# A change to a kernel

A Trainium2 kernel in raw Bass. Each change is traced through the code before it is run; then its result is given, and at the end why.

## The inputs

The reference program's inputs, by name, type and shape:

~~~text
x: float32 [64, 64, 128]
ctx_1024: float32 [64, 64, 128]
g_xattn: float32 [1]
g_ffn: float32 [1]
L0_xattn_ln1_g: float32 [128]
L0_xattn_ln1_b: float32 [128]
L0_xattn_ln2_g: float32 [128]
L0_xattn_ln2_b: float32 [128]
L0_xattn_Wq: float32 [128, 128]
L0_xattn_Wk: float32 [128, 128]
L0_xattn_Wv: float32 [128, 128]
L0_xattn_Wfc: float32 [128, 128]
L0_ffn_Wg: float32 [128, 8]
L0_ffn_Ws1: float32 [128, 256]
L0_ffn_Ws3: float32 [128, 256]
L0_ffn_Ws2: float32 [256, 128]
L0_ffn_We1: float32 [8, 128, 256]
L0_ffn_We3: float32 [8, 128, 256]
L0_ffn_We2: float32 [8, 256, 128]
~~~

## The kernel

This version passes the check below. Parts that the changes do not touch are left out, as marked.

~~~python
from contextlib import ExitStack
import concourse.bass as bass
from concourse import mybir
ALU = mybir.AluOpType
ACT = mybir.ActivationFunctionType
AX_X = mybir.AxisListType.X
F32 = mybir.dt.float32
F32R = mybir.dt.float32r
I32 = mybir.dt.int32
P = 128
EPS = 1e-5
def gated_attention_and_experts(nc, x, ctx_in, g_xattn, g_ffn, ln1_g, ln1_b, ln2_g, ln2_b,
                                wq, wk, wv, wfc, wg, ws1, ws3, ws2, we1, we3, we2, out, w_dram):
    B, L, D = x.shape
    E, _, F = we1.shape
    HEADS = 16
    HD = D // HEADS
    SCALE = float(HD) ** -0.5
    NT = B * L // P
    HG = HEADS // 2
    CG = HG * HD
    NE = E + 1
    FH = F // P
    CH = 4
    NC = NT // CH
    CT = CH * P
    UP = 2 * F
    EW = UP + FH * D
    WALL = NE * EW
    WSL = 2 * P
    SPLITS = WALL // WSL
    WS_FROM = NT - 1 - SPLITS
    T = B * L
# ... lines 34 to 48 stand in the diff
    assert B % 2 == 0 and L == 64 and D == P and WALL % WSL == 0 and 0 < WS_FROM < 6 and T % ROWS == 0 and NT == 32
# ... lines 50 to 63 stand in the diff
        xT_hi = sb("xT_hi", [P, NC, CT], F32R)
        xT_lo = sb("xT_lo", [P, NC, CT], F32R)
        wq_sb = sb("wq_sb", [P, D])
        wk_sb = sb("wk_sb", [P, D])
# ... lines 68 to 74 left out
        ident = sb("ident", [P, P])
        head_ab = sb("head_ab", [P, 2, HG])
        head_mask = sb("head_mask", [P, HG])
        stats = sb("stats", [P, 2, 6])
        mv = sb("mv", [P, 2, 2, 2])
# ... lines 80 to 82 left out
        rstd_b = sb("rstd_b", [P, 2, 2])
        scale_in = sb("scale_in", [P, 2, 2])
        minus_half = sb("minus_half", [P, 2])
        eps = sb("eps", [P, 2])
        norm = sb("norm", [P, 2, 2, D])
# ... lines 88 to 100 left out
        mv2 = sb("mv2", [P, 2, 2])
        xT_f32 = sb("xT_f32", [P, 2, D])
        order = sb("order", [P, E])
        top1 = sb("top1", [P, NT])
# ... lines 105 to 111 stand in the diff
        place = sb("place", [P, E * GT])
        carry = sb("carry", [P, NG + 1, E])
# ... lines 114 to 147 stand in the diff
        p_x2_turn = ps[:, 6, 0:D]
        p_x2_late = ps[:, 7, 0:D]
        p_q = ps[:, 1, 0:P]
        p_v = ps[:, 1, 256:256 + 2 * CG].rearrange("p (a h d) -> p a h d", a=2, d=HD)
# ... lines 152 to 157 left out
        p_totals = ps[:, 7, 2 * D + 64:2 * D + 64 + E]
        p_logit = ps[:, 7, 2 * D:2 * D + NT * E].rearrange("p (t e) -> p t e", e=E)
        x_in = [sem(f"x_in{i}") for i in range(4)]
        c_in = [sem(f"c_in{i}") for i in range(4)]
# ... lines 162 to 203 left out
        xn2_turned = sem("xn2_turned")
        xT_lo_ready = sem("xT_lo_ready")
        w_hi_ready = sem("w_hi_ready")
        w_split = sem("w_split")
        logits_ready = sem("logits_ready")
        gate_exp = sem("gate_exp")
        route = sem("route")
        g_ready = sem("g_ready")
# ... lines 212 to 218 stand in the diff
        rows_zero = sem("rows_zero")
        tables_ready = sem("tables_ready")
        table_step = sem("table_step")
# ... lines 222 to 225 left out
        slots_ready = sem("slots_ready")
        scattered = sem("scattered")
        wbuf_in = [sem(f"wbuf{i}_in") for i in range(WBUF)]
        xrows_in = [sem(f"xrows{i}_in") for i in range(XBUF)]
        rows_turned = sem("rows_turned")
        rows_hi = sem("rows_hi")
        rows_lo = sem("rows_lo")
        low_done = sem("low_done")
        yT_ready = sem("yT_ready")
# ... lines 235 to 240 stand in the diff
        block = stack.enter_context(nc.Block())
        FIRST, LAST = -3, NT + 5
# ... lines 243 to 253 left out
        def within(i):
            return not isinstance(i, int) or 0 <= i < NT
        def reused(i, n=2):
# ... lines 257 to 266 stand in the diff
        def w_down(n, low, f):
# ... lines 268 to 274 stand in the diff
        def splits(t):
            return not isinstance(t, int) or WS_FROM <= t < WS_FROM + SPLITS
# ... lines 277 to 295 stand in the diff
                    sp.wait_ge(w_in, 64)
            blocks = xs.rearrange("(n p r) d -> n p (r d)", p=P, r=ZROWS)
            def load_slice(j):
                if j >= RING:
                    sp.wait_ge(w_split, j - RING + 1)
                e, part = divmod(j, 3)
                if part < 2:
                    src = ((we1, we3)[part][e] if e < E else (ws1, ws3)[part])
                    to = w_raw[:, j % RING, :]
                else:
                    src = (we2[e] if e < E else ws2).rearrange("(h f) d -> f h d", f=P)
# ... lines 307 to 351 stand in the diff
                sp.dma_start(ot[:, o, :], x_sb[:, o, :]).then_inc(out_done, 16)
            sp.wait_ge(out_done, 16 * NC)
        @block.gpsimd
        def _(pool):
            pool.memset(ident[:, :], 0.0).then_inc(ident_zero, 1)
# ... lines 357 to 364 left out
            pool.affine_select(out=head_ab[:, :, :], in_=head_ab[:, :, :], compare_op=ALU.is_ge, fill=0.0,
                               base=HD - 1, pattern=[[CG, 2], [HD, HG]], channel_multiplier=-1).then_inc(mask_step, 1)
            pool.wait_ge(mask_step, 3)
            pool.tensor_tensor(head_mask[:, :], head_ab[:, 0, :], head_ab[:, 1, :], ALU.add).then_inc(mask_ready, 1)
            pool.wait_ge(mask_ready, 1)
            pool.iota(order[:, :], [[-1, E]], base=E, channel_multiplier=0,
                      allow_small_or_imprecise_dtypes=True).then_inc(consts_ready, 1)
            pool.memset(minus_half[:, :], -0.5)
            pool.memset(eps[:, :], EPS).then_inc(scale_step, 1)
# ... lines 374 to 385 stand in the diff
                                   pattern=[[-1, P]], channel_multiplier=1)
                pool.affine_select(out=earlier[:, :, :], in_=earlier[:, :, :], compare_op=ALU.is_ge, fill=0.0, base=-1,
                                   pattern=[[1, E], [-1, E]], channel_multiplier=0)
                for n, t in begins.items():
# ... lines 390 to 398 stand in the diff
                    pool.wait_ge(rows_zero, 16 * (XALL // (P * ZROWS)))
                for k in range(2):
                    pool.indirect_dma_start(out=xs, out_offset=bass.IndirectOffsetOnAxis(pos[:, k, i:i + 1], 0),
                                            in_=c_sb[:, i, :], in_offset=None).then_inc(scattered, 16)
            def variance_late(i, b):
                pool.wait_ge(aggr2_done, i + 1)
                pool.tensor_tensor(var_b_eps[:, 1:2], mv2[:, b, 1:2], eps[:, 0:1], ALU.add).then_inc(var2_done, 1)
# ... lines 406 to 411 left out
            def step(t, b):
# ... lines 413 to 460 left out
                if splits(t):
                    pool.wait_ge(w_hi_ready, t - WS_FROM + 1)
                    s = w_slice(t)
                    pool.tensor_tensor(w_lo[:, s], w_raw[:, (t - WS_FROM) % RING, :], w_hi[:, s].bitcast(F32),
                                       ALU.subtract).then_inc(w_split, 1)
                i = t - 3
                if isinstance(t, int) and t >= NT and within(i):
                    variance_late(i, m)
# ... lines 469 to 504 stand in the diff
                act.dma_start(t[:, :], src).then_inc(w_in, 16)
            for k, src in enumerate((ln1_g, ln1_b, ln2_g, ln2_b)):
# ... lines 507 to 512 left out
            def gate_exponentials(g):
                t0, t1 = GROUPS[g]
                if g > 0:
                    act.wait_ge(pos_ready, g)
                act.wait_ge(logits_ready, t1)
                act.activation(by_tile(gate_tmp[:, 0, 0:(t1 - t0) * E]), p_logit[:, t0:t1, :], ACT.Exp,
                               scale=-1.0).then_inc(gate_exp, 1)
# ... lines 520 to 587 left out
            def silu(n):
                for f in range(FH):
                    act.wait_ge(g_ready, n * FH + f + 1)
                    if n > 0:
                        act.wait_ge(h_done, (n - 1) * FH + f + 1)
                    else:
                        act.wait_ge(o_ready, NT)
                    act.activation(act_g[:, f, :], ps[:, up_bank(f, 0), :], ACT.Silu).then_inc(silu_done, 1)
            def high(n):
                for f in range(FH):
                    act.wait_ge(h_done, n * FH + f + 1)
                    if n >= 2:
# ... lines 600 to 607 stand in the diff
                if n >= 2:
                    act.wait_ge(y_turned, n - 1)
                act.activation(yT[:, n % 2, :], ps[:, 4 + n % 2, :], ACT.Copy).then_inc(yT_ready, 1)
            def unit(n):
# ... lines 612 to 626 stand in the diff
            dve.wait_ge(v_static, 1)
# ... lines 628 to 630 left out
            def then(instruction):
                count[0] += 1
                instruction.then_inc(route, 1)
                dve.wait_ge(route, count[0])
            def routing(g, part):
# ... lines 636 to 649 left out
                if part == 0:
                    if g == 0:
                        then(dve.tensor_scalar(gate3[:, :], gate[:, 1:2], 1.0 / 3.0, None, ALU.mult))
                        dve.wait_ge(tables_ready, 1)
                        dve.wait_ge(consts_ready, 2)
                    dve.wait_ge(gate_exp, g + 1)
                    then(dve.tensor_scalar(gt, gt, 1.0, None, ALU.add))
                    then(dve.reciprocal(gt, gt))
                    then(dve.tensor_reduce(top1[:, tiles], gt, AX_X, ALU.max))
# ... lines 659 to 664 stand in the diff
                    pick(gt2, top2[:, tiles], pick2)
                if part == 4:
# ... lines 667 to 673 left out
            def places(g):
                t0, t1 = GROUPS[g]
                tiles, m = slice(t0, t1), t1 - t0
                pick1, pick2, key = (by_tile(gate_tmp[:, k, 0:m * E]) for k in (2, 3, 4))
                at = place[:, 0:E * m].rearrange("p (e t) -> p e t", e=E)
                dve.wait_ge(ranked, g + 1)
                then(dve.tensor_tensor(at, p_rank[:, 0:E * m].rearrange("p (e t) -> p e t", e=E),
                                       region[:, :].unsqueeze(2).broadcast_to([P, E, m]), ALU.add))
                at = place[:, 0:E * m].rearrange("p (e t) -> p t e", e=E)
                then(dve.tensor_tensor(key, at, pick1, ALU.mult))
                then(dve.tensor_reduce(rank[:, tiles], key, AX_X, ALU.add))
                dve.tensor_copy(pos[:, 0, tiles], rank[:, tiles])
                then(dve.tensor_tensor(key, at, pick2, ALU.mult))
                then(dve.tensor_reduce(share[:, tiles], key, AX_X, ALU.add))
                dve.tensor_copy(pos[:, 1, tiles], share[:, tiles]).then_inc(pos_ready, 1)
            def shares():
# ... lines 690 to 722 stand in the diff
            def step(t, b):
                m = 1 - b
                for g, last in enumerate(COUNT_STEP):
# ... lines 726 to 753 left out
                if within(i):
                    dve.bn_stats(stats2[:, :], x_sb[:, i, :]).then_inc(stats2_done, 1)
                i = t + 3
                if within(i):
                    for k in range(4):
# ... lines 759 to 765 stand in the diff
                i = t - 4
                if within(i):
                    if within(t + 2):
# ... lines 769 to 781 stand in the diff
                                             op0=ALU.mult, op1=ALU.add).then_inc(x2_ready, 1)
# ... lines 783 to 800 left out
                if within(i):
# ... lines 802 to 804 left out
                    for s in range(2):
                        r = slice(L * s, L * s + L)
                        last = dve.tensor_tensor(
# ... lines 808 to 810 left out
                    last.then_inc(attn_ready, 1)
            def hidden(n):
                for f in range(FH):
# ... lines 814 to 879 stand in the diff
            combine()
        @block.tensor
        def _(pe):
            pe.wait_ge(consts_ready, 1)
            pe.wait_ge(w_in, 64)
            def count_before(g):
                t0, t1 = GROUPS[g]
                m = (t1 - t0) * E
                pe.wait_ge(counted, g + 1)
                pe.matmul(p_rank[:, 0:m], not_before[:, :], chosen[:, 0:m], start=True, stop=False)
                pe.matmul(p_rank[:, 0:m], ones[:, :], so_far[:, 0:m], start=False, stop=False)
                pe.matmul(p_rank[:, 0:m].rearrange("p (e t) -> p e t", e=E), ones[:, :],
                          carry[:, g, :].unsqueeze(2).broadcast_to([P, E, t1 - t0]), start=False,
                          stop=True).then_inc(ranked, 1)
            def step(t, b):
# ... lines 895 to 914 left out
                if within(t):
                    for g in range(2):
                        for s in range(2):
                            c = slice(CG * g, CG * g + CG)
                            o = slice(L * s, L * s + L)
                            last = pe.matmul(ps[o, 2 + g, :], qT[c, b, o],
                                             k_mask[c, b, s, :, :].rearrange("p h k -> p (h k)"), start=True, stop=True)
                    last.then_inc(s_ready, 1)
                if within(t - 3) or within(t - 6):
                    pe.wait_ge(x2_ready, min(t - 2, NT) if isinstance(t, int) else t - 2)
# ... lines 925 to 930 stand in the diff
                if within(i):
# ... lines 932 to 970 left out
                if within(i):
                    pe.wait_ge(xn2_ready, i + 1)
                    if not within(t + 1) and reused(i, 1):
# ... lines 974 to 980 stand in the diff
                    pe.wait_ge(probT_done, i * 2 + 2)
                    if reused(i, 1):
                        pe.wait_ge(attn_ready, i)
                    for hp in range(NHP):
                        last = pe.matmul(p_o[:, hp, :, :].rearrange("p b v -> p (b v)"), probT[:, m, hp, :],
                                         v_mov[:, m, hp, :, :].rearrange("p b v -> p (b v)"), start=True, stop=True)
                    last.then_inc(o_ready, 1)
            def up_half(n, f):
                c = x_chunk(n)
                for which, done in ((1, u_ready), (0, g_ready)):
                    if n > 0:
                        pe.wait_ge(h_done if which else silu_done, (n - 1) * FH + f + 1)
                    o = ps[:, up_bank(f, which), :]
                    pe.matmul(o, w_up(n, False, which, f), xT_hi[:, c, :], start=True, stop=False)
# ... lines 995 to 1014 stand in the diff
                    hi = h_hi[:, m, f, :]
                    pe.matmul(o, w_down(n, False, f), hi, start=f == 0, stop=False)
                    pe.matmul(o, w_down(n, True, f), hi, start=False, stop=False)
# ... lines 1018 to 1031 stand in the diff
                if n == 0:
                    pe.wait_ge(xT_f32_ready, NT - 3)
                else:
                    pe.wait_ge(y_taken, n)
                for k in range(CH):
                    last = pe.transpose(ps[:, 6, k * P:(k + 1) * P], yT[:, n % 2, k * P:(k + 1) * P], ident[:, :])
                last.then_inc(y_turned, 1)
            def first():
                pe.wait_ge(xT_f32_ready, NT - 4)
                up_half(0, 1)
            def unit(n):
                if n == TAIL_UNIT + 1:
# ... lines 1044 to 1057 stand in the diff
_INS = ['x', 'ctx_1024', 'g_xattn', 'g_ffn', 'L0_xattn_ln1_g', 'L0_xattn_ln1_b', 'L0_xattn_ln2_g', 'L0_xattn_ln2_b',
        'L0_xattn_Wq', 'L0_xattn_Wk', 'L0_xattn_Wv', 'L0_xattn_Wfc', 'L0_ffn_Wg', 'L0_ffn_Ws1', 'L0_ffn_Ws3',
        'L0_ffn_Ws2', 'L0_ffn_We1', 'L0_ffn_We3', 'L0_ffn_We2']
_OUTS = [((64, 64, 128), 'float32')]
# ... lines 1062 to 1078 left out
    got = tuple(r.results[0][f"out_{i}_dram"] for i in range(len(_OUTS)))
    return got[0]
~~~

## The check

Each version is built for the chip and then run in the instruction-level simulator with its race detector on. The run must end, and the outputs must be finite and agree with the reference within bounds. A version can fail by a data race, a semaphore race, a deadlock, NaN or inf, wrong values, a read of memory that it has not written, or a refusal by the build. The simulator fills memory that was never written with NaN and refuses most reads of bytes that still belong to an earlier tile.

## Change 1, to the kernel above

~~~diff
--- before.py
+++ after.py
@@ -34,15 +34,19 @@
     ROWS = CT
     SLOTS = (2 * T + E * (ROWS - 1)) // ROWS
     JMAX = T // ROWS
-    XROWS = (E - 1) * T + SLOTS * ROWS
-    ZROWS = 16
+    DYN = SLOTS - E
+    XROWS = (E - 1) * T + (DYN + 1) * ROWS
+    XW = D + 2
+    ZROWS = 8
+    YROWS = 2 * T + P * ZROWS
     XALL = -(-XROWS // (P * ZROWS)) * P * ZROWS
     WBUF = 3
     RING = 6
     XBUF = 4
     SHARED = NC
+    BEFORE = 6
     UNITS = SHARED + SLOTS
-    GROUPS = [(0, 16), (16, 24), (24, 32)]
+    GROUPS = [(0, 8), (8, 16), (16, 24), (24, 28), (28, 32)]
     NG = len(GROUPS)
     VW = 2 * HD + 2
     NHP = HEADS // 2
@@ -50,14 +54,15 @@
     xt = x.rearrange("(t b) l d -> (b l) t d", b=2)
     ct = ctx_in.rearrange("(t b) l d -> (b l) t d", b=2)
     ot = out.rearrange("(t b) l d -> (b l) t d", b=2)
-    xs = nc.dram_tensor("expert_rows", (XALL, D), F32).ap()
+    xs = nc.dram_tensor("expert_rows", (XALL, XW), F32).ap()
+    ys = nc.dram_tensor("token_sums", (YROWS, D), F32).ap()
     with ExitStack() as stack:
         def sb(name, shape, dt=F32):
             return stack.enter_context(nc.sbuf_tensor(name, shape, dt))
         def sem(name):
             return stack.enter_context(nc.semaphore(name))
         x_sb = sb("x_sb", [P, NT, D])
-        c_sb = sb("c_sb", [P, NT, D])
+        c_sb = sb("c_sb", [P, NT, XW])
         w_raw = sb("w_raw", [P, RING, WSL])
         w_hi = sb("w_hi", [P, WALL], F32R)
         w_lo = sb("w_lo", [P, WALL], F32R)
@@ -105,7 +110,7 @@
         top2 = sb("top2", [P, NT])
         rank = sb("rank", [P, NT])
         share = sb("share", [P, NT])
-        GT = 16
+        GT = max(z - a for a, z in GROUPS)
         gate_tmp = sb("gate_tmp", [P, 5, GT * E])
         chosen = sb("chosen", [P, E * GT])
         so_far = sb("so_far", [P, E * GT])
@@ -114,34 +119,38 @@
         pos = sb("pos", [P, 2, NT], I32)
         ones = sb("ones", [P, P])
         not_before = sb("not_before", [P, P])
-        begins = {n: sb(f"begins{n}", [P, E * n]) for n in (8, 16)}
+        zeros = sb("zeros", [P, ZROWS * XW])
+        begins = {n: sb(f"begins{n}", [P, E * n]) for n in (4, 8)}
         region = sb("region", [P, E])
-        steps512 = sb("steps512", [P, JMAX])
+        steps512 = sb("steps512", [P, JMAX - 1])
         earlier = sb("earlier", [P, E, E])
-        slot_id = sb("slot_id", [P, SLOTS])
-        slot_less = sb("slot_less", [P, SLOTS])
-        cmp_j = sb("cmp_j", [P, E, JMAX])
+        slot_id = sb("slot_id", [P, DYN])
+        slot_less = sb("slot_less", [P, DYN])
+        cmp_j = sb("cmp_j", [P, E, JMAX - 1])
         cmp_e = sb("cmp_e", [P, E, E])
-        cmp_s = sb("cmp_s", [P, SLOTS, E])
+        cmp_s = sb("cmp_s", [P, DYN, E])
         n_slots = sb("n_slots", [P, E])
         slot_from = sb("slot_from", [P, E])
-        slot_e = sb("slot_e", [P, SLOTS])
-        slot_c = sb("slot_c", [P, SLOTS])
-        slot_w = sb("slot_w", [P, SLOTS], I32)
-        slot_row = sb("slot_row", [P, SLOTS], I32)
+        slot_e = sb("slot_e", [P, DYN])
+        slot_c = sb("slot_c", [P, DYN])
+        slot_at = sb("slot_at", [P, DYN])
+        slot_w = sb("slot_w", [P, DYN], I32)
+        slot_row = sb("slot_row", [P, DYN], I32)
+        second = sb("second", [P, 2, CH])
+        y_at = sb("y_at", [P, SLOTS, CH], I32)
         wbuf_hi = sb("wbuf_hi", [P, WBUF, EW], F32R)
         wbuf_lo = sb("wbuf_lo", [P, WBUF, EW], F32R)
         h = prob[:, :, :, :].rearrange("p b h k -> p (b h k)")[:, 0:FH * CT].rearrange("p (f q) -> p f q", f=FH)
         yrows = prob[:, :, :, :].rearrange("p b h k -> p (b h k)")[:, FH * CT:2 * FH * CT].rearrange("p (m q) -> p m q", m=2)
         act_g = probT[:, :, :, :].rearrange("p b h q -> p (b h q)")[:, 0:FH * CT].rearrange("p (f q) -> p f q", f=FH)
         yT = k_mask[:, :, :, :, :].rearrange("p b s h k -> p (b s h k)")[:, 0:2 * CT].rearrange("p (m q) -> p m q", m=2)
-        xrows = c_sb[:, 0:XBUF * CH, :].rearrange("p (m k) d -> p m (k d)", m=XBUF)
+        xrows = c_sb[:, 0:XBUF * CH, :].rearrange("p (m k) d -> p m k d", m=XBUF)
+        got1 = c_sb[:, :, :].rearrange("p t d -> p (t d)")[:, 0:NT * D].rearrange("p (t d) -> p t d", d=D)
         got2 = xT_lo[:, :, :].bitcast(F32).rearrange("p c (k d) -> p (c k) d", d=D)
         h_hi = sb("h_hi", [P, 2, FH, CT], F32R)
         h_lo = sb("h_lo", [P, 2, FH, CT], F32R)
         def by_tile(v):
             return v.rearrange("p (t e) -> p t e", e=E)
-        zeros = h_lo[:, :, :, :].bitcast(F32).rearrange("p m f q -> p (m f q)")
         ps = stack.enter_context(nc.psum_tensor("ps", [P, 8, 512], F32))
         p_in = ps[:, 0, 0:2 * D].rearrange("p (a d) -> p a d", a=2)
         p_x2 = ps[:, 0, 2 * D:3 * D]
@@ -212,7 +221,6 @@
         u_ready = sem("u_ready")
         h_done = sem("h_done")
         h_hi_done = sem("h_hi_done")
-        h_lo_done = sem("h_lo_done")
         y_ready = sem("y_ready")
         silu_done = sem("silu_done")
         zeros_set = sem("zeros_set")
@@ -235,6 +243,9 @@
         y_turned = sem("y_turned")
         y_taken = sem("y_taken")
         ys_stored = [sem(f"ys{i}_stored") for i in range(2)]
+        second_found = sem("second_found")
+        scaled = sem("scaled")
+        shares_ready = sem("shares_ready")
         got = [sem(f"got{c}") for c in range(NC)]
         first_added = sem("first_added")
         result_ready = sem("result_ready")
@@ -257,10 +268,16 @@
             return not isinstance(i, int) or i >= n
         def up_bank(f, which):
             return 2 * (1 - f) + which
+        def slot_of(n):
+            return n - BEFORE if BEFORE <= n < BEFORE + SLOTS else None
+        def chunk_of(n):
+            return n if n < BEFORE else n - SLOTS
         def w_of(n, low):
-            if n < SHARED:
-                return (w_lo if low else w_hi)[:, E * EW:NE * EW]
-            return (wbuf_lo if low else wbuf_hi)[:, (n - SHARED) % WBUF, :]
+            s = slot_of(n)
+            if s is not None and s >= E:
+                return (wbuf_lo if low else wbuf_hi)[:, (s - E) % WBUF, :]
+            e = E if s is None else s
+            return (w_lo if low else w_hi)[:, e * EW:(e + 1) * EW]
         def w_up(n, low, which, f):
             at = which * F + f * P
             return w_of(n, low)[:, at:at + P]
@@ -268,7 +285,7 @@
             at = UP + f * D
             return w_of(n, low)[:, at:at + D]
         def x_chunk(n):
-            return n if n < SHARED else (n - SHARED) % 2
+            return chunk_of(n) if slot_of(n) is None else slot_of(n) % 2
         def xT_tile(t, i):
             flat = t[:, :, :].rearrange("p c t -> p (c t)")
             return flat[:, i * P:(i + 1) * P] if isinstance(i, int) else flat[:, bass.ts(i, P)]
@@ -277,19 +294,27 @@
         def w_slice(t):
             t = t - WS_FROM
             return slice(t * WSL, (t + 1) * WSL) if isinstance(t, int) else bass.ts(t, WSL)
-        GATE_STEP = [22, 30, None]
-        COUNT_STEP = [24, 32, None]
-        RANK_STEP = [25, 33, None]
+        GATE_STEP = [14, 22, 30, 34, None]
+        COUNT_STEP = [16, 24, 32, 36, None]
+        RANK_STEP = [17, 25, 33, 37, None]
         TAIL_UNIT = 4
         TURN_FROM = 1
-        SLOT_AHEAD = 2
+        def turned_in(n):
+            if n == BEFORE - 1:
+                return [BEFORE, BEFORE + 1]
+            return [n + 2] if n >= BEFORE and slot_of(n + 2) is not None else []
+        def scatter_tiles(t):
+            if 18 <= t < NT:
+                return range(t - 18, t - 17)
+            return {NT: [14], NT + 1: [15], NT + 2: [16, 17], NT + 3: [18, 19], NT + 4: [20, 21],
+                    NT + 5: [22, 23]}.get(t, [])
         def x2_bank(t):
             return p_x2 if t <= NT else p_x2_turn if t == NT + 1 else p_x2_late
         IN_FROM = [0, 4, 8, 20]
         @block.sync
         def _(sp):
             for k, (i0, i1) in enumerate(zip(IN_FROM, IN_FROM[1:] + [NT])):
-                sp.dma_start(c_sb[:, i0:i1, :], ct[:, i0:i1, :]).then_inc(c_in[k], 16)
+                sp.dma_start(c_sb[:, i0:i1, 0:D], ct[:, i0:i1, :]).then_inc(c_in[k], 16)
                 sp.dma_start(x_sb[:, i0:i1, :], xt[:, i0:i1, :]).then_inc(x_in[k], 16)
                 if k == 0:
                     sp.wait_ge(small_in, 16 * 7)
@@ -307,45 +332,49 @@
                     to = w_raw[:, j % RING, :].rearrange("p (h d) -> p h d", h=FH)
                 sp.dma_start(to, src).then_inc(w_slice_in[j % RING], 16)
             def clear_rows(n):
-                sp.dma_start(blocks[n], zeros).then_inc(rows_zero, 16)
+                sp.dma_start(blocks[n], zeros[:, :]).then_inc(rows_zero, 16)
             for j in range(SPLITS):
                 load_slice(j)
                 if j == RING - 1:
-                    sp.wait_ge(zeros_set, 1)
-                    for n in range(RING):
-                        clear_rows(n)
-                if RING <= j < XALL // (P * ZROWS):
-                    clear_rows(j)
-            def rows_of(table, s):
-                at = sp.value_load(slot_row[0:1, s:s + 1], min_val=0, max_val=XROWS - ROWS)
-                return table[bass.ds(at, ROWS), :].rearrange("(p r) d -> p (r d)", p=P)
+                    sp.wait_ge(zeros_set, 2)
+                if j >= RING:
+                    for n in range(4 * (j - RING), 4 * (j - RING) + 4):
+                        if n < XALL // (P * ZROWS):
+                            clear_rows(n)
             def load_rows(s):
+                at = s * T if s < E else sp.value_load(slot_row[0:1, s - E:s - E + 1], min_val=0, max_val=XROWS - ROWS)
                 if s >= XBUF:
-                    sp.wait_ge(rows_turned, s - XBUF + 1)
-                sp.dma_start(xrows[:, s % XBUF, :], rows_of(xs, s)).then_inc(xrows_in[s % XBUF], 16)
+                    sp.wait_ge(rows_lo, s - XBUF + 1)
+                rows = xs[at:at + ROWS, :] if s < E else xs[bass.ds(at, ROWS), :]
+                sp.dma_start(xrows[:, s % XBUF, :, :].rearrange("p k d -> p (k d)"),
+                             rows.rearrange("(p r) d -> p (r d)", p=P)).then_inc(xrows_in[s % XBUF], 16)
             def load_weights(s):
-                if s >= WBUF:
-                    sp.wait_ge(y_ready, SHARED + s - WBUF + 1)
-                e = sp.value_load(slot_w[0:1, s:s + 1], min_val=0, max_val=(E - 1) * EW)
+                b = (s - E) % WBUF
+                e = sp.value_load(slot_w[0:1, s - E:s - E + 1], min_val=0, max_val=(E - 1) * EW)
+                if s - E >= WBUF:
+                    sp.wait_ge(y_ready, BEFORE + s - WBUF + 1)
                 for to, of in ((wbuf_hi, w_hi), (wbuf_lo, w_lo)):
-                    sp.dma_start(to[:, s % WBUF, :].bitcast(F32),
-                                 of[:, bass.ds(e, EW)].bitcast(F32)).then_inc(wbuf_in[s % WBUF], 16)
-            def store_sums(s):
-                sp.wait_ge(y_taken, SHARED + s + 1)
-                sp.dma_start(rows_of(xs, s), yrows[:, s % 2, :]).then_inc(ys_stored[s % 2], 16)
+                    sp.dma_start(to[:, b, :].bitcast(F32), of[:, bass.ds(e, EW)].bitcast(F32)).then_inc(wbuf_in[b], 16)
+            sp.wait_ge(w_split, SPLITS)
             sp.wait_ge(slots_ready, 1)
-            sp.wait_ge(w_split, SPLITS)
-            for s in range(WBUF):
+            for s in range(E, E + WBUF):
                 load_weights(s)
             sp.wait_ge(scattered, 16 * 2 * NT)
-            for s in range(XBUF):
+            for s in range(XBUF + 2):
                 load_rows(s)
             for s in range(SLOTS):
-                if s + WBUF < SLOTS:
+                if s + XBUF + 2 < SLOTS:
+                    load_rows(s + XBUF + 2)
+                if E + WBUF <= s + WBUF < SLOTS:
                     load_weights(s + WBUF)
-                if s + XBUF < SLOTS:
-                    load_rows(s + XBUF)
-                store_sums(s)
+            for m in range(2):
+                sp.wait_ge(ys_stored[m], 64 * ((SLOTS + 1 - m) // 2))
+            sp.wait_ge(y_ready, UNITS)
+            for c in range(NC):
+                for k, to in enumerate((got1, got2)):
+                    at = k * T + c * CT
+                    sp.dma_start(to[:, c * CH:(c + 1) * CH, :].rearrange("p t d -> p (t d)"),
+                                 ys[at:at + CT, :].rearrange("(p r) d -> p (r d)", p=P)).then_inc(got[c], 16)
             for c in range(NC):
                 o = slice(c * CH, (c + 1) * CH)
                 sp.wait_ge(result_ready, c + 1)
@@ -374,12 +403,17 @@
             pool.wait_ge(scale_step, 1)
             SC = 6
             def tables():
-                pool.memset(zeros, 0.0).then_inc(zeros_set, 1)
+                pool.memset(zeros[:, :], 0.0).then_inc(zeros_set, 1)
+                pool.wait_ge(zeros_set, 1)
+                pool.iota(zeros[:, :].rearrange("p (r d) -> p r d", d=XW)[:, :, D], [[1, ZROWS]], base=T,
+                          channel_multiplier=ZROWS, allow_small_or_imprecise_dtypes=True).then_inc(zeros_set, 1)
+                pool.iota(c_sb[:, :, D].rearrange("p (c k) -> p c k", k=CH), [[CT, NC], [1, CH]], base=0,
+                          channel_multiplier=CH, allow_small_or_imprecise_dtypes=True)
                 pool.memset(ones[:, :], 1.0)
                 pool.memset(not_before[:, :], -1.0)
                 pool.memset(earlier[:, :, :], 1.0)
-                pool.memset(begins[8][:, :], 1.0)
-                pool.memset(begins[16][:, :], 1.0)
+                for b in begins.values():
+                    pool.memset(b[:, :], 1.0)
                 pool.memset(carry[:, 0, :], 0.0).then_inc(table_step, 1)
                 pool.wait_ge(table_step, 1)
                 pool.affine_select(out=not_before[:, :], in_=not_before[:, :], compare_op=ALU.is_ge, fill=0.0, base=0,
@@ -390,9 +424,9 @@
                     pool.memset(t[:, :].rearrange("p (e t) -> p e t", e=E)[:, :, 0:1], 0.0)
                 exact = dict(channel_multiplier=0, allow_small_or_imprecise_dtypes=True)
                 pool.iota(region[:, :], [[T, E]], base=0, **exact)
-                pool.iota(steps512[:, :], [[ROWS, JMAX]], base=0, **exact)
-                pool.iota(slot_id[:, :], [[1, SLOTS]], base=0, **exact)
-                pool.iota(slot_less[:, :], [[1, SLOTS]], base=-JMAX, **exact).then_inc(tables_ready, 1)
+                pool.iota(steps512[:, :], [[ROWS, JMAX - 1]], base=ROWS, **exact)
+                pool.iota(slot_id[:, :], [[1, DYN]], base=0, **exact)
+                pool.iota(slot_less[:, :], [[1, DYN]], base=1 - JMAX, **exact).then_inc(tables_ready, 1)
             def scatter(i):
                 pool.wait_ge(pos_ready, 1 + [i < z for _, z in GROUPS].index(True))
                 if i == 0:
@@ -469,36 +503,26 @@
                     scale_late(i, m)
                 if t == 0:
                     tables()
-                if 26 <= t < 38 and t - 26 < 12:
-                    scatter(t - 26)
-            def low(n):
-                for f in range(FH):
-                    pool.wait_ge(h_hi_done, n * FH + f + 1)
-                    pool.tensor_tensor(h_lo[:, n % 2, f, :], h[:, f, :], h_hi[:, n % 2, f, :].bitcast(F32),
-                                       ALU.subtract).then_inc(h_lo_done, 1)
+                for i in scatter_tiles(t):
+                    scatter(i)
+            def scatter_sums(n):
+                s = slot_of(n)
+                pool.wait_ge(y_taken, n + 1)
+                for k in range(CH):
+                    pool.indirect_dma_start(out=ys, out_offset=bass.IndirectOffsetOnAxis(y_at[:, s, k:k + 1], 0),
+                                            in_=yrows[:, s % 2, k * D:(k + 1) * D], in_offset=None).then_inc(
+                                                ys_stored[s % 2], 16)
             def unit(n):
-                if n == 0:
-                    for i in range(12, 16):
+                if n == TAIL_UNIT:
+                    for i in range(24, 28):
                         scatter(i)
-                if n == 1:
-                    for i in range(16, 24):
+                if n == TAIL_UNIT + 1:
+                    for i in range(28, 32):
                         scatter(i)
-                if n == TAIL_UNIT:
-                    for i in range(24, 32):
-                        scatter(i)
-                if SHARED <= n + 1 < UNITS:
-                    low(n + 1)
-            def gather():
-                for m in range(2):
-                    pool.wait_ge(ys_stored[m], 16 * ((SLOTS + 1 - m) // 2))
-                for i in range(NT):
-                    for k, to in enumerate((c_sb, got2)):
-                        pool.indirect_dma_start(out=to[:, i, :], out_offset=None, in_=xs,
-                                                in_offset=bass.IndirectOffsetOnAxis(pos[:, k, i:i + 1], 0)).then_inc(
-                                                    got[i // CH], 16)
+                if n >= TURN_FROM and slot_of(n - 1) is not None:
+                    scatter_sums(n - 1)
             attention_steps(step, lambda: None, unit)
             expert_units(unit)
-            gather()
         @block.scalar
         def _(act):
             for t, src in ((wq_sb, wq), (wk_sb, wk), (wv_sb, wv), (wfc_sb, wfc)):
@@ -600,8 +624,8 @@
                         act.wait_ge(y_ready, n - 1)
                     act.activation(h_hi[:, n % 2, f, :], h[:, f, :], ACT.Copy).then_inc(h_hi_done, 1)
             def high_rows(n):
-                act.wait_ge(rows_turned, n - SHARED + 1)
-                act.wait_ge(g_ready, (x_chunk(n) + 1 if n < SHARED + 2 else n - 1) * FH)
+                act.wait_ge(rows_turned, slot_of(n) + 1)
+                act.wait_ge(g_ready, (x_chunk(n) + 1 if slot_of(n) < 2 else n - 1) * FH)
                 act.activation(xT_hi[:, x_chunk(n), :], ps[:, 7, :], ACT.Copy).then_inc(rows_hi, 1)
             def take_sums(n):
                 act.wait_ge(y_ready, n + 1)
@@ -612,15 +636,31 @@
                 if n == 0:
                     high(0)
                 if n == TAIL_UNIT:
-                    gate_exponentials(2)
+                    gate_exponentials(NG - 1)
+                if n == BEFORE - 1:
+                    take_sums(n)
+                    for slot in turned_in(n):
+                        high_rows(slot)
+                    silu(n + 1)
+                    high(n + 1)
+                    return
                 if n + 1 < UNITS:
                     silu(n + 1)
-                    if SHARED <= n + SLOT_AHEAD < UNITS:
-                        high_rows(n + SLOT_AHEAD)
+                    for slot in turned_in(n):
+                        high_rows(slot)
                     high(n + 1)
                 take_sums(n)
+            def scale_sums():
+                for c in range(NC):
+                    act.wait_ge(got[c], 16 * 2)
+                    if c == 0:
+                        act.wait_ge(shares_ready, 1)
+                    for i in range(c * CH, (c + 1) * CH):
+                        last = act.activation(got1[:, i, :], got1[:, i, :], ACT.Copy, scale=top1[:, i:i + 1])
+                    last.then_inc(scaled, 1)
             attention_steps(step, lambda: silu(0), unit)
             expert_units(unit)
+            scale_sums()
         @block.vector
         def _(dve):
             dve.memset(v_mov[:, :, :, :, :], 0.0).then_inc(v_static, 1)
@@ -659,6 +699,7 @@
                 if part == 1:
                     pick(gt, top1[:, tiles], pick1)
                 if part == 2:
+                    dve.tensor_scalar(c_sb[:, tiles, D + 1], rank[:, tiles], -1.0, float(E + 1), ALU.mult, ALU.add)
                     then(dve.scalar_tensor_tensor(out=gt2, in0=pick1, scalar=-4.0, in1=gt, op0=ALU.mult, op1=ALU.add))
                     then(dve.tensor_reduce(top2[:, tiles], gt2, AX_X, ALU.max))
                 if part == 3:
@@ -690,33 +731,33 @@
                 then(dve.tensor_tensor(share[:, :], top1[:, :], top2[:, :], ALU.add))
                 then(dve.reciprocal(share[:, :], share[:, :]))
                 then(dve.tensor_scalar(share[:, :], share[:, :], gate3[:, 0:1], None, ALU.mult))
-                then(dve.tensor_tensor(top1[:, :], top1[:, :], share[:, :], ALU.mult))
-                then(dve.tensor_tensor(top2[:, :], top2[:, :], share[:, :], ALU.mult))
+                dve.tensor_tensor(top1[:, :], top1[:, :], share[:, :], ALU.mult)
+                dve.tensor_tensor(top2[:, :], top2[:, :], share[:, :], ALU.mult).then_inc(shares_ready, 1)
             def slot_table():
                 def over(v, shape, axis):
                     return v.unsqueeze(axis).broadcast_to(shape)
                 dve.wait_ge(totals_ready, 1)
-                then(dve.tensor_tensor(cmp_j[:, :, :], over(p_totals, [P, E, JMAX], 2),
-                                       over(steps512[:, :], [P, E, JMAX], 1), ALU.is_gt))
+                then(dve.tensor_tensor(cmp_j[:, :, :], over(p_totals, [P, E, JMAX - 1], 2),
+                                       over(steps512[:, :], [P, E, JMAX - 1], 1), ALU.is_gt))
                 then(dve.tensor_reduce(n_slots[:, :], cmp_j[:, :, :], AX_X, ALU.add))
                 then(dve.tensor_tensor(cmp_e[:, :, :], earlier[:, :, :], over(n_slots[:, :], [P, E, E], 1), ALU.mult))
                 then(dve.tensor_reduce(slot_from[:, :], cmp_e[:, :, :], AX_X, ALU.add))
-                start = over(slot_from[:, :], [P, SLOTS, E], 1)
-                then(dve.tensor_tensor(cmp_s[:, :, :], over(slot_id[:, :], [P, SLOTS, E], 2), start, ALU.is_ge))
+                start = over(slot_from[:, :], [P, DYN, E], 1)
+                then(dve.tensor_tensor(cmp_s[:, :, :], over(slot_id[:, :], [P, DYN, E], 2), start, ALU.is_ge))
                 then(dve.tensor_reduce(slot_e[:, :], cmp_s[:, :, :], AX_X, ALU.add))
                 then(dve.tensor_tensor(cmp_s[:, :, :], cmp_s[:, :, :], start, ALU.mult))
                 then(dve.tensor_reduce(slot_c[:, :], cmp_s[:, :, :], AX_X, ALU.max))
                 then(dve.tensor_scalar(slot_w[:, :], slot_e[:, :], -1.0, float(EW), ALU.add, ALU.mult))
-                then(dve.scalar_tensor_tensor(out=slot_e[:, :], in0=slot_e[:, :], scalar=float(JMAX),
+                then(dve.scalar_tensor_tensor(out=slot_at[:, :], in0=slot_e[:, :], scalar=float(JMAX),
                                               in1=slot_less[:, :], op0=ALU.mult, op1=ALU.add))
-                then(dve.tensor_tensor(slot_e[:, :], slot_e[:, :], slot_c[:, :], ALU.subtract))
-                dve.tensor_scalar(slot_row[:, :], slot_e[:, :], float(ROWS), None, ALU.mult).then_inc(slots_ready, 1)
+                then(dve.tensor_tensor(slot_at[:, :], slot_at[:, :], slot_c[:, :], ALU.subtract))
+                dve.tensor_scalar(slot_row[:, :], slot_at[:, :], float(ROWS), None, ALU.mult).then_inc(slots_ready, 1)
             def normalise(i, b):
                 if within(i):
                     dve.wait_ge(scale_ready, i + 1)
                     if reused(i):
                         dve.wait_ge(norm_turned, i - 1)
-                    dve.tensor_scalar(norm[:, b, 0, :], c_sb[:, i, :], mv[:, b, 0, 0:1], scale_in[:, b, 0:1],
+                    dve.tensor_scalar(norm[:, b, 0, :], c_sb[:, i, 0:D], mv[:, b, 0, 0:1], scale_in[:, b, 0:1],
                                       ALU.subtract, ALU.mult)
                     dve.tensor_scalar(norm[:, b, 1, :], x_sb[:, i, :], mv[:, b, 1, 0:1], scale_in[:, b, 1:2],
                                       ALU.subtract, ALU.mult).then_inc(norm_ready, 1)
@@ -759,7 +800,7 @@
                         if isinstance(i, int) and i == IN_FROM[k]:
                             dve.wait_ge(c_in[k], 16)
                             dve.wait_ge(x_in[k], 16)
-                    dve.bn_stats(stats[:, 0, :], c_sb[:, i, :])
+                    dve.bn_stats(stats[:, 0, :], c_sb[:, i, 0:D])
                     dve.bn_stats(stats[:, 1, :], x_sb[:, i, :]).then_inc(stats_done, 1)
                 if not norm_first:
                     normalise(t + 2, b)
@@ -769,13 +810,14 @@
                         dve.wait_ge(scale_ready, t + 3)
                     else:
                         dve.wait_ge(tail_step, i - (NT - 6) + 1)
-                    dve.tensor_scalar(c_sb[:, i, :], x_sb[:, i, :], mv2[:, b, 0:1], rstd_b[:, b, 1:2], ALU.subtract,
+                    dve.tensor_scalar(c_sb[:, i, 0:D], x_sb[:, i, :], mv2[:, b, 0:1], rstd_b[:, b, 1:2], ALU.subtract,
                                       ALU.mult).then_inc(xn2_ready, 1)
                 i = t - 2
                 if within(i):
                     dve.wait_ge(fc_ready, i + 1)
-                    if t in RANK_STEP:
-                        places(RANK_STEP.index(t))
+                if t in RANK_STEP:
+                    places(RANK_STEP.index(t))
+                if within(i):
                     if isinstance(i, int) and i == 0:
                         dve.wait_ge(gate_ready, 1)
                     dve.scalar_tensor_tensor(out=x_sb[:, i, :], in0=p_out, scalar=gate[:, 0:1], in1=x_sb[:, i, :],
@@ -814,66 +856,70 @@
                     dve.wait_ge(u_ready, n * FH + f + 1)
                     dve.wait_ge(silu_done, n * FH + f + 1)
                     if n > 0:
-                        if n - 1 < SHARED:
-                            dve.wait_ge(low_done, (n - 1) * FH + f + 1)
-                        else:
-                            dve.wait_ge(h_lo_done, (n - 1 - SHARED) * FH + f + 1)
+                        dve.wait_ge(low_done, (n - 1) * FH + f + 1)
                     dve.tensor_tensor(h[:, f, :], ps[:, up_bank(f, 1), :], act_g[:, f, :], ALU.mult).then_inc(h_done, 1)
-                if n < SHARED:
-                    for f in range(FH):
-                        dve.wait_ge(h_hi_done, n * FH + f + 1)
-                        if n >= 2:
-                            dve.wait_ge(y_ready, n - 1)
-                        elif n == 0:
-                            dve.wait_ge(rows_zero, 16 * (XALL // (P * ZROWS)))
-                        dve.tensor_tensor(h_lo[:, n % 2, f, :], h[:, f, :], h_hi[:, n % 2, f, :].bitcast(F32),
-                                          ALU.subtract).then_inc(low_done, 1)
+                for f in range(FH):
+                    dve.wait_ge(h_hi_done, n * FH + f + 1)
+                    if n >= 2:
+                        dve.wait_ge(y_ready, n - 1)
+                    dve.tensor_tensor(h_lo[:, n % 2, f, :], h[:, f, :], h_hi[:, n % 2, f, :].bitcast(F32),
+                                      ALU.subtract).then_inc(low_done, 1)
             def low_rows(n):
-                dve.wait_ge(rows_hi, n - SHARED + 1)
+                s = slot_of(n)
+                dve.wait_ge(xrows_in[s % XBUF], 16 * (s // XBUF + 1))
+                if s >= 2:
+                    dve.wait_ge(rows_lo, s - 1)
+                dve.tensor_scalar(second[:, s % 2, :], xrows[:, s % XBUF, :, D + 1],
+                                  float(s + 1) if s < E else slot_e[:, s - E:s - E + 1], float(T),
+                                  ALU.not_equal, ALU.mult).then_inc(second_found, 1)
+                dve.wait_ge(rows_hi, s + 1)
                 c = x_chunk(n)
-                dve.tensor_tensor(xT_lo[:, c, :], ps[:, 7, :], xT_hi[:, c, :].bitcast(F32),
-                                  ALU.subtract).then_inc(rows_lo, 1)
+                dve.tensor_tensor(xT_lo[:, c, :], ps[:, 7, :], xT_hi[:, c, :].bitcast(F32), ALU.subtract)
+                dve.wait_ge(second_found, s + 1)
+                dve.tensor_tensor(y_at[:, s, :], second[:, s % 2, :], xrows[:, s % XBUF, :, D],
+                                  ALU.add).then_inc(rows_lo, 1)
             def add_sums(n):
                 dve.wait_ge(y_turned, n + 1)
-                if n < SHARED:
-                    o = slice(n * CH, (n + 1) * CH)
-                    to = x_sb[:, o, :].rearrange("p t d -> p (t d)")
+                s = slot_of(n)
+                if s is None:
+                    c = chunk_of(n)
+                    to = x_sb[:, c * CH:(c + 1) * CH, :].rearrange("p t d -> p (t d)")
                     dve.scalar_tensor_tensor(out=to, in0=ps[:, 6, :], scalar=gate3[:, 0:1], in1=to, op0=ALU.mult,
                                              op1=ALU.add).then_inc(y_taken, 1)
                 else:
-                    m = (n - SHARED) % 2
-                    if n - SHARED >= 2:
-                        dve.wait_ge(ys_stored[m], 16 * ((n - SHARED) // 2))
-                    dve.tensor_copy(yrows[:, m, :], ps[:, 6, :]).then_inc(y_taken, 1)
+                    if s >= 2:
+                        dve.wait_ge(ys_stored[s % 2], 64 * (s // 2))
+                    dve.tensor_copy(yrows[:, s % 2, :], ps[:, 6, :]).then_inc(y_taken, 1)
             def unit(n):
                 if n == TAIL_UNIT:
                     for part in range(5):
-                        routing(2, part)
+                        routing(NG - 1, part)
                 if n == TAIL_UNIT + 1:
-                    places(2)
+                    places(NG - 1)
                     slot_table()
-                if n == SHARED:
+                if n == BEFORE:
                     shares()
+                if n == BEFORE - 1:
+                    add_sums(n - 1)
+                for slot in turned_in(n):
+                    low_rows(slot)
                 if n + 1 < UNITS:
-                    if SHARED <= n + SLOT_AHEAD < UNITS:
-                        low_rows(n + SLOT_AHEAD)
                     hidden(n + 1)
-                if n >= TURN_FROM:
+                if n >= TURN_FROM and n != BEFORE - 1:
                     add_sums(n - 1)
             def combine():
                 for c in range(NC):
-                    dve.wait_ge(got[c], 16 * 2 * CH)
+                    dve.wait_ge(got[c], 16 * 2)
                     if c == 0:
-                        dve.wait_ge(y_taken, SHARED)
+                        dve.wait_ge(y_taken, UNITS)
                     for i in range(c * CH, (c + 1) * CH):
-                        last = dve.scalar_tensor_tensor(out=x_sb[:, i, :], in0=c_sb[:, i, :], scalar=top1[:, i:i + 1],
+                        last = dve.scalar_tensor_tensor(out=x_sb[:, i, :], in0=got2[:, i, :], scalar=top2[:, i:i + 1],
                                                         in1=x_sb[:, i, :], op0=ALU.mult, op1=ALU.add)
                     last.then_inc(first_added, 1)
                     dve.wait_ge(first_added, c + 1)
-                    for i in range(c * CH, (c + 1) * CH):
-                        last = dve.scalar_tensor_tensor(out=x_sb[:, i, :], in0=got2[:, i, :], scalar=top2[:, i:i + 1],
-                                                        in1=x_sb[:, i, :], op0=ALU.mult, op1=ALU.add)
-                    last.then_inc(result_ready, 1)
+                    dve.wait_ge(scaled, c + 1)
+                    o = slice(c * CH, (c + 1) * CH)
+                    dve.tensor_tensor(x_sb[:, o, :], x_sb[:, o, :], got1[:, o, :], ALU.add).then_inc(result_ready, 1)
             attention_steps(step, lambda: hidden(0), unit)
             expert_units(unit)
             add_sums(UNITS - 1)
@@ -925,6 +971,8 @@
                 i = t - 6
                 if within(i):
                     pe.wait_ge(xT_f32_ready, i + 1)
+                    if t > NT and t in GATE_STEP:
+                        pe.wait_ge(gate_exp, GATE_STEP.index(t) + 1)
                     pe.matmul(p_logit[:, i, :], xT_f32[:, b, :], wg_raw[:, :], start=True,
                               stop=True).then_inc(logits_ready, 1)
                 i = t + 1
@@ -974,7 +1022,7 @@
                         pe.wait_ge(xT_f32_ready, i)
                     if isinstance(t, int) and t == NT + 1:
                         pe.wait_ge(attn_ready, NT)
-                    pe.transpose(x2_bank(t), c_sb[:, i, :], ident[:, :]).then_inc(xn2_turned, 1)
+                    pe.transpose(x2_bank(t), c_sb[:, i, 0:D], ident[:, :]).then_inc(xn2_turned, 1)
                 i = t - 1
                 if within(i):
                     pe.wait_ge(v_out, i + 1)
@@ -995,20 +1043,19 @@
                     pe.matmul(o, w_up(n, False, which, f), xT_lo[:, c, :], start=False, stop=False)
                     pe.matmul(o, w_up(n, True, which, f), xT_hi[:, c, :], start=False, stop=True).then_inc(done, 1)
             def up(n):
-                if n < SHARED:
-                    pe.wait_ge(xT_lo_ready, (n + 1) * CH)
+                s = slot_of(n)
+                if s is None:
+                    pe.wait_ge(xT_lo_ready, (chunk_of(n) + 1) * CH)
                 else:
-                    pe.wait_ge(rows_lo, n - SHARED + 1)
-                    pe.wait_ge(wbuf_in[(n - SHARED) % WBUF], 32 * ((n - SHARED) // WBUF + 1))
+                    pe.wait_ge(rows_lo, s + 1)
+                    if s >= E:
+                        pe.wait_ge(wbuf_in[(s - E) % WBUF], 32 * ((s - E) // WBUF + 1))
                 for f in range(FH):
                     up_half(n, f)
             def down(n):
                 m = n % 2
                 for f in range(FH):
-                    if n < SHARED:
-                        pe.wait_ge(low_done, n * FH + f + 1)
-                    else:
-                        pe.wait_ge(h_lo_done, (n - SHARED) * FH + f + 1)
+                    pe.wait_ge(low_done, n * FH + f + 1)
                     if f == 0 and n >= 2:
                         pe.wait_ge(yT_ready, n - 1)
                     o = ps[:, 4 + m, :]
@@ -1018,14 +1065,14 @@
                     last = pe.matmul(o, w_down(n, False, f), h_lo[:, m, f, :], start=False, stop=f == FH - 1)
                 last.then_inc(y_ready, 1)
             def turn_rows(n):
-                s = n - SHARED
+                s = slot_of(n)
                 pe.wait_ge(xrows_in[s % XBUF], 16 * (s // XBUF + 1))
                 if s > 0:
                     pe.wait_ge(rows_lo, s)
                 else:
                     pe.wait_ge(slots_ready, 1)
                 for k in range(CH):
-                    last = pe.transpose(ps[:, 7, k * P:(k + 1) * P], xrows[:, s % XBUF, k * D:(k + 1) * D], ident[:, :])
+                    last = pe.transpose(ps[:, 7, k * P:(k + 1) * P], xrows[:, s % XBUF, k, 0:D], ident[:, :])
                 last.then_inc(rows_turned, 1)
             def turn_sums(n):
                 pe.wait_ge(yT_ready, n + 1)
@@ -1044,14 +1091,18 @@
                     pe.wait_ge(gate_exp, NG)
                     pe.wait_ge(counted, NG)
                     pe.matmul(p_totals, ones[:, :], carry[:, NG, :], start=True, stop=True).then_inc(totals_ready, 1)
-                    count_before(2)
-                if SHARED <= n + SLOT_AHEAD < UNITS:
-                    turn_rows(n + SLOT_AHEAD)
+                    count_before(NG - 1)
+                if n == BEFORE - 1:
+                    down(n)
+                    turn_sums(n - 1)
+                for slot in turned_in(n):
+                    turn_rows(slot)
                 if n + 1 < UNITS:
                     up(n + 1)
-                down(n)
-                if n >= TURN_FROM:
-                    turn_sums(n - 1)
+                if n != BEFORE - 1:
+                    down(n)
+                    if n >= TURN_FROM:
+                        turn_sums(n - 1)
             attention_steps(step, first, unit)
             expert_units(unit)
             turn_sums(UNITS - 1)
~~~

### Trace

1. Hunks in order.
- Constants: `DYN`, `XW`, `ZROWS = 8`, `YROWS`, `BEFORE = 6`, five `GROUPS`.
- DRAM: `xs` widens to 130 columns; `ys` is new.
- SBUF: `c_sb` widens; `zeros` becomes its own tensor; slot tables shrink; `slot_at`, `second`, `y_at` are new; `got1` aliases `c_sb`.
- Semaphores: `h_lo_done` goes; `second_found`, `scaled`, `shares_ready` come.
- `w_of`, `x_chunk`, step lists, `turned_in`, `scatter_tiles`.
- SP: clearing, row and weight loads, final loads of `ys`.
- Pool: `tables`, scatters, `scatter_sums`; `low` and `gather` removed.
- ACT: unit order, `scale_sums`. DVE: tag column, slot tables, `low_rows`, `add_sums`, `combine`. PE: a `gate_exp` wait, `up`, `down`, unit order.

2. Sizes. `load_slice` uses three slices per expert, so EW = 768 and F = 256. E = 8 gives WALL = 6912, SPLITS = 27, WS_FROM = 4, which satisfies the assert. SLOTS = 12280 // 512 = 23, DYN = 15, UNITS = 31. XROWS = 28672 + 16*512 = 36864, exactly 36 blocks of 1024 rows. SBUF gains about 4.8 KB (zeros, columns, `y_at`) and loses over 2.5 KB (`gate_tmp` and others); the total cannot be formed.

3. Clearing. For j = 6, n = 0..3; for j = 14, n = 32..35; j = 15 starts at 36 and clears nothing. All 36 blocks are cleared. SP waits `zeros_set, 2`, and Pool waits 1 between the memset and the iota. `load_slice(14)` needs `w_split` 9, reached at step 12, so `scatter(0)` at step 18 can meet `rows_zero`.

4. Does any scatter precede its places? RANK_STEP 17, 25, 33, 37 give `pos_ready` 1..4. Tile 8 is scattered at step 26, tile 16 at 34, tiles 24..27 in unit 4. Tiles 28..31 in unit 5 wait for 5, which DVE's `places(4)` gives at the head of unit 5. All 32 tiles are scattered once: 18..31 give 0..13, the dictionary 14..23. This closes.

5. Tags. Column D of tile 4c+k, partition p, is 512c + 4p + k. The final load puts `ys` row 512c + 4p + r in the same place. `float(E + 1)` minus the rank code (order is E - e) is e + 1; the lines of `pick` that set `rank` are left out, though `order` and the `rank` read fit that code. `second` is 0 when the tag equals s + 1 or `slot_e`, otherwise 4096, so `y_at` selects the correct half. The weighted subtraction now lands in `slot_at`, so `slot_e` survives.

6. Padding rows carry 4096 + (row mod 1024) and tag 0, giving 8192..9215, below YROWS = 9216. Within one slot these are distinct. Can two slots hit the same padding row? Partly filled adjacent dynamic slots of two experts may both cover rows 512..1023 of their regions. `scatter_sums(n)` waits only `y_taken`, and the `ys_stored` wait in `add_sums` orders s with s-2, not s-1. Those writes are therefore unordered for such data. The rows are never read, and scattered DMAs already run unordered on `xs`, though there at distinct rows. This stays open as a race risk, not as a value fault.

7. Slot table. `steps512` is 512..3584, so `n_slots` counts extra blocks. For an expert e, `slot_at` = 8(e+1) + id - 7 - from = 8e + 1 + (id - from). The largest row is 28672 + 512*15 = 36352 = XROWS - ROWS. In bounds.

8. Row ring. `load_rows(4)` waits `rows_lo` 1, `load_rows(22)` waits 19. `rows_lo` is on the `y_at` instruction, DVE's last use of that buffer, and PE's transposes precede `rows_hi`. Before unit 5 ends, `turned_in(5)` = [6, 7]: PE runs `down(5)`, `turn_sums(4)`, the two turns, `up(6)`. ACT runs `take_sums(5)`, two `high_rows`, `silu(6)`. DVE runs `add_sums(4)`, two `low_rows`, `hidden(6)`. `down(5)` needs `low_done` from DVE unit 4; `turn_sums(4)` needs `y_taken` 4, also unit 4. No cycle.

9. Weights. Slots 8..10 load first; slot 11 at loop s = 8 waits `y_ready` 15, which is unit 14, slot 8, the buffer's former user. It follows `load_rows(14)`, waiting `rows_lo` 11, reached in unit 14. Slot 11's weights are needed by `up(17)`. No deadlock. Static slots read `w_hi` and `w_lo` directly; `sp.wait_ge(w_split, SPLITS)` precedes the row loads PE waits for.

10. Removed Pool `low`: DVE now writes `h_lo` for all units under `h_hi_done` and `y_ready, n - 1`, and PE waits `low_done` in every unit. `h` reuse waits `low_done`. Closed. `xT_hi` chunks 0 and 1 are reused after `g_ready`; chunks 6 and 7 remain for units 29 and 30.

11. PSUM bank 7 in the tail. At step 34 ACT reads `p_logit` while PE would write logits and `p_x2_late`; the new `pe.wait_ge(gate_exp, GATE_STEP.index(t) + 1)` stands before both. `count_before(3)` and `places(3)` at 37 are new there; the bank of `p_rank` and the waits around it are in lines left out. The Trainium skill's PSUM page says that two engines on one bank and quadrant collide even at disjoint columns, so this is a risk without a demonstrated failure.

12. Finish. `ys_stored` receives 64 per slot: 12 slots for m = 0, 11 for m = 1, matching `(SLOTS + 1 - m) // 2`. `y_ready, UNITS` guards the aliases `got1` and `got2`. `got[c]` reaches 32 from two loads. ACT scales after `shares_ready`; DVE adds after `scaled`. Token rows all come from scatters, since every token has a first and second expert, so no unwritten row is read.

13. Semaphores: each in-flight row buffer has its own, with totals waited for on shared ones. The DMA page's warning about an intermediate count does not bite, because 64 is the full count before the next slot of that parity.

14. Weighing: no certain failure is found. The riskiest new accesses are the padding writes to `ys` and the tail use of bank 7, the latter guarded by the `gate_exp` line. The forecast is a pass, with a data race as the likeliest alternative.

Verdict before the run: it passes the check (chance of passing: 66 in 100).

### Result

The version failed with a data race.

~~~text
RaceCondition: Single-core race (core 0)
WRITE(token_sums) without proper synchronization with prior op WRITE(token_sums) that updates ys0_stored to 400, but this WRITE only waited on ys0_stored >= 384. Both are SDMA packets (numbered per (queue, engine) ring, over the whole run, in the order their producers registered them): prior is packet #112 on SWDGE queue 0 (qPoolDynamic) engine 13; current is packet #116 on SWDGE queue 0 (qPoolDynamic) engine 13: same ring (engine 13), but no packet from #112 up to (not including) #116 carries DMB or WB, and a bit on the later packet itself orders nothing before it. Remedy: DMB or WB on the ea [cut]
Prior Instruction I-1972 :  PL DMACopy out=[dt.float32@token_sums_set:[[128, 9216], [1, 128]]] in=[dt.float32@prob_set+1024:[[2048, 128], [1, 128]], dt.int32@y_at_set+48:[[92, 128], [1, 1]], R[Pool_last_index_1970]] queue=qPoolDynamic mode=Copy oob_is_err=True cce_op=AluOpType.bypass single_packet=False ant_dge_precooked=False  update:S[ys0_stored]+=16
Current Instruction I-1985 :  PL DMACopy out=[dt.float32@token_sums_set:[[128, 9216], [1, 128]]] in=[dt.float32@prob_set+1536:[[2048, 128], [1, 128]], dt.int32@y_at_set+52:[[92, 128], [1, 1]], R[Pool_last_index_1983]] queue=qPoolDynamic mode=Copy oob_is_err=True cce_op=AluOpType.bypass single_packet=False ant_dge_precooked=False  update:S[ys1_stored]+=16
~~~

## Trying a fix

Step 6 found this. Both writes are `scatter_sums`: `y_at_set+48` is slot 12, k = 0, raising `ys0_stored` to 384 + 16 = 400; `y_at_set+52` is slot 13, k = 0. Slot 13 must wait for 448, slot 12's full count; the same applies to every adjacent pair.

~~~diff
--- before.py
+++ after.py
@@ -509,4 +509,6 @@
                 s = slot_of(n)
                 pool.wait_ge(y_taken, n + 1)
+                if s > 0:
+                    pool.wait_ge(ys_stored[(s - 1) % 2], 64 * ((s + 1) // 2))
                 for k in range(CH):
                     pool.indirect_dma_start(out=ys, out_offset=bass.IndirectOffsetOnAxis(y_at[:, s, k:k + 1], 0),
~~~

Slot s now waits for all 64 increments of slot s - 1, so padding rows shared by any two slots are ordered through the chain; slot 13 waits for 448. Within a slot the 512 rows stay distinct. The awaited scatters were issued earlier by Pool itself, so no cycle arises, and later increments of that semaphore follow the wait. The remaining risk is a fault after slot 13, in the final loads or `combine`, which the first message hid. Chance of passing: 85 in 100.

The patched version passed the check.

The pass confirms that waiting for the preceding slot's full count orders the padding writes; the patched version was not run on a chip. It cures the fault and keeps the change, but gives up the overlap between adjacent slots' scatters, also where their rows differ. "the same applies to every adjacent pair" is too wide: slot 7 takes the lower half of the 1024 padding positions and slot 8 the upper.

## Why change 1 failed

Being on one ring orders no two writes: the message and the Trainium skill's DMA page both say so. The message also names descriptor barrier bits, but what this kernel's code controls is distinct addresses or a wait for the full count. Before the change, `store_sums` wrote each slot's sums back to that slot's own rows of `xs`, so no two slots overlapped.

On a chip the colliding rows are never read (`got` loads stop at 2T) and, by the code, carry zero sums, so only the checker objects; not run.

The trace in hindsight. Step 6 reached the cause and then let it go: "This stays open as a race risk, not as a value fault." The check rejects any unordered pair of writes that overlap, so a row that is never read gives no cover. Its comparison with the scatters into `xs` already held the difference, distinct rows there and repeated rows here. It also left "for such data" unweighed. The two choices of 4096 tokens make 8192 rows over 8 experts, a mean of 1024, so counts between 513 and 1023 are to be expected, and two neighbouring experts with such counts have one partly filled dynamic slot each, on the same half.

Step 14 then listed the padding writes among the riskiest accesses and named a guard only for bank 7, yet forecast a pass. Step 13 counts completions correctly, but those per-parity counts leave slot s unordered against s-1, which is what the added wait supplies. The bank 7 risk of step 11 sits in lines that the patched version keeps unchanged, and the check passed there.

To carry over. When a change scatters padding to dummy rows, check that the dummy addresses differ between all scatters that no semaphore orders, because this check reports overlapping writes even to rows that nothing reads.
